# A change to a kernel

A Trainium2 kernel in raw Bass. Each change is traced through the code before it is run; then its result is given, and at the end why.

## The kernel

This version passes the check below. Parts that the changes do not touch are left out, as marked.

~~~python
import math
from contextlib import ExitStack
import concourse.bass as bass
from concourse import mybir
F32 = mybir.dt.float32
BF16 = mybir.dt.bfloat16
F16 = mybir.dt.float16
I32 = mybir.dt.int32
U32 = mybir.dt.uint32
ALU = mybir.AluOpType
ACT = mybir.ActivationFunctionType
AX = mybir.AxisListType.X
ds = bass.ds
N, D, E = 1250, 512, 20000
TP, NT = 125, 10
KC = D // 128
EC = E // TP
# ... lines 18 to 22 left out
class Sig:
    def __init__(self, nc, name):
        self.sem, self.base, self.count = nc.alloc_semaphore(name), 0, 0
    def up(self, k=1):
        self.count += k
        return self.sem, k
# ... lines 29 to 31 left out
    def now(self):
        return self.sem, self.count
# ... lines 34 to 44 left out
    def sb(self, name, shape, dt=F32):
        return self.enter_context(self.nc.sbuf_tensor(f"{name}_{self.k}", shape, dt))
# ... lines 47 to 60 left out
def row(t, i):
# ... lines 62 to 78 left out
class Norm:
# ... lines 80 to 113 left out
    def dve_load(self, k):
# ... lines 115 to 119 left out
        dve.tensor_scalar(self.rows(k), self.g.X[:, k, :], self.mv[:, k, 0:1], self.rs[:, k:k + 1],
                          ALU.subtract, ALU.mult).then_inc(*self.normed.up())
# ... lines 122 to 164 left out
def prepare(g, edges, x, src, dst, edge_attr, W_edge, att_edge, W0, b0):
    nc = g.nc
    dve, pe, pool, sp, act = nc.vector, nc.tensor, nc.gpsimd, nc.sync, nc.scalar
    NW, BATCH = N + 2, 8
    g.X = g.keep("x_res", [TP, NT, D])
    g.ident = g.keep("ident", [128, 128])
# ... lines 171 to 180 left out
    g.posi = edges.enter_context(nc.sbuf_tensor("edge_slots", [TP, EC], I32))
    g.PS = g.ctx.enter_context(nc.psum_tensor("psum", [128, 8, 512], F32))
    with Stage(g) as s:
# ... lines 184 to 192 left out
        ge, oh, cum = early(TP, NT + 1, EC), early(TP, NT, EC), early(TP, NT, EC)
# ... lines 194 to 207 left out
        L = [b[:, 0:BATCH * 128].rearrange("p (c n) -> p c n", n=128) for b in ring]
# ... lines 209 to 212 left out
        bb, di = s.sb("b", [TP, D]), s.sb("dinv", [TP, NT])
# ... lines 214 to 221 left out
        evac, one, mm, kept = s.sig("rows_made"), s.sig("onehots"), s.sig("summed"), s.sig("added")
# ... lines 223 to 226 left out
        sums, taken = s.sig("ct_rows_used"), s.sig("tile_added")
# ... lines 228 to 235 left out
        def sp_program():
# ... lines 237 to 243 left out
            sp.dma_start(bb[:], bcast(b0, TP)).then_inc(*consts.up(16))
# ... lines 245 to 266 left out
        def pool_program():
# ... lines 268 to 288 left out
            pool.tensor_copy(g.identb[:], g.ident[:]).then_inc(*p.up())
# ... lines 290 to 305 left out
        def pe_counts(j):
            u = j % 2
            pe.wait_ge(*target_hot.at(j + 1))
            for w, (a, b) in enumerate(SPANS):
                if j:
                    pe.wait_ge(*kept.at(3 * (j - 1) + w + 1))
# ... lines 312 to 362 left out
        def dve_positions():
# ... lines 364 to 368 left out
            for b in range(NT + 1):
                dve.tensor_scalar(ge[:, b, :], dstf[:], float(TP * b), None, ALU.is_ge).then_inc(*v.up())
            dve.wait_ge(*v.now())
            step(dve.tensor_tensor(oh, ge[:, 0:NT, :], ge[:, 1:NT + 1, :], ALU.subtract))
# ... lines 373 to 376 left out
            dve.tensor_tensor(cnt[:, 1:NT], cum[:, 1:NT, EC - 1], cum[:, 0:NT - 1, EC - 1],
                              ALU.subtract).then_inc(*v.up())
            dve.wait_ge(*v.now())
            dve.nop().then_inc(*counts.up())
            step(dve.tensor_reduce(pos[:], ge[:, 1:NT, :].rearrange("p b c -> p c b"), AX, ALU.add))
            dve.scalar_tensor_tensor(E8[:, :, 1], pos[:], -float(TP), dstf[:], ALU.mult, ALU.add).then_inc(*v.up())
            dve.wait_ge(*p.at(READY))
            dve.wait_ge(*summed.at(1))
            step(dve.tensor_scalar(tot[:], g.PS[0:TP, 5, 0:NT], 1.0, float(BLK - 1), ALU.max, ALU.add))
# ... lines 386 to 389 left out
            step(dve.tensor_tensor(off[:], cblk[:], nblk[:], ALU.subtract))
            step(dve.scalar_tensor_tensor(off[:], off[:], float(BLK), g.PS[0:TP, 4, 0:NT], ALU.mult, ALU.add))
            step(dve.tensor_scalar(off[:], off[:], -1.0, None, ALU.add))
            step(dve.tensor_tensor(off[:, 1:NT], off[:, 1:NT], cum[:, 0:NT - 1, EC - 1], ALU.subtract))
# ... lines 394 to 402 left out
            step(dve.scalar_tensor_tensor(pos[:], lowf[:], float(NB * CH), hif[:], ALU.mult, ALU.add))
            step(dve.tensor_copy(posi[:], pos[:]))
            step(dve.tensor_scalar(dnext[:], E8[:, :, 1], 1.0, None, ALU.add))
        def dve_edge_terms():
            step = Chain(dve, v)
            step(dve.memset(blkb[:], 0.0))
            for b in range(NT - 1):
                step(dve.scalar_tensor_tensor(blkb[:], blkf[:], cblk[:, b:b + 1], blkb[:], ALU.is_ge, ALU.add))
# ... lines 411 to 434 left out
        def dve_counts():
# ... lines 436 to 440 left out
            dve.wait_ge(*kept.at(3 * NB))
            dve.tensor_copy(g.deg[:, 0:1], C[:, 0, N:N + 1]).then_inc(*v.up())
            dve.tensor_tensor(g.deg[:, 1:NT], C[:, 1:NT, N], C[:, 0:NT - 1, N], ALU.subtract).then_inc(*v.up())
            dve.wait_ge(*v.now())
            dve.tensor_scalar(di[:], g.deg[:], 1.0, None, ALU.add).then_inc(*degree.up())
            for n in range(NT - 1, -1, -1):
                if n:
                    step(dve.tensor_tensor(C[:, n, 0:N], C[:, n, 0:N], C[:, n - 1, 0:N], ALU.subtract))
                own = C[:, n, n * TP:(n + 1) * TP]
                dve.tensor_tensor(own, own, g.ident[0:TP, 0:TP], ALU.add).then_inc(*counted.up())
# ... lines 451 to 460 left out
        def dve_place(i):
            u, cols = i % 2, slice(BATCH * i, BATCH * (i + 1))
            if i >= 2:
                dve.wait_ge(*sorted_.at(i - 1))
            dve.tensor_tensor(L[u], g.iota[0:TP, None, 0:128].to_broadcast([TP, BATCH, 128]),
                              lowf[:, cols, None].to_broadcast([TP, BATCH, 128]), ALU.is_equal).then_inc(*placed.up())
# ... lines 467 to 486 left out
        def dve_program():
# ... lines 488 to 494 left out
            for t in range(NT):
                if t in (0, 4, 8, 9):
                    dve.wait_ge(*sums.at({0: 1, 4: 2, 8: 3, 9: 4}[t]))
                dve.scalar_tensor_tensor(y[t % 2], g.PS[0:TP, t % 8, :], di[:, t:t + 1], bb[:], ALU.mult,
# ... lines 499 to 507 left out
        def act_totals(j):
            b = act.value_load(g.blk_tile[0:1, j:j + 1], min_val=0, max_val=NT - 1)
            for w, (x0, x1) in enumerate(SPANS):
                act.wait_ge(*mm.at(3 * j + w + 1))
                act.activation(row(C, b)[:, x0:x1], g.PS[0:TP, TOTAL + w, 0:x1 - x0], ACT.Copy).then_inc(*kept.up())
# ... lines 513 to 541 left out
class Aggregate:
    GROUPS = ((0, 4), (4, 8), (8, NT))
    LOADS = ((0, 0, 5), (0, 5, NT), (1, 0, NT), (2, 0, NT))
    def __init__(self, g, s, H):
        self.g, self.H = g, H
        self.ct = [s.sb(f"ag_ct{i}", [128, NT, (t1 - t0) * TP]) for i, (t0, t1) in enumerate(self.GROUPS)]
        self.loaded = [s.sig(f"counts_loaded{n}") for n in range(len(self.LOADS))]
        self.summed, self.taken = s.sig("ct_rows_used"), s.sig("tile_added")
    def sp_program(self):
        sp, CT = self.g.nc.sync, self.g.CT.rearrange("(k s) d -> s k d", s=128)
        for n, (i, k0, k1) in enumerate(self.LOADS):
            t0, t1 = self.GROUPS[i]
            sp.dma_start(self.ct[i][:, k0:k1, :], CT[:, k0:k1, t0 * TP:t1 * TP]).then_inc(*self.loaded[n].up(16))
    def pe_program(self, row_made):
        pe, g = self.g.nc.tensor, self.g
        for i, (t0, t1) in enumerate(self.GROUPS):
            for k in range(NT):
                if i == 0:
                    pe.wait_ge(*row_made(k))
                for n, load in enumerate(self.LOADS):
                    if load[0:2] == (i, k):
                        pe.wait_ge(*self.loaded[n].at(16))
                for t in range(t0, t1):
# ... lines 565 to 568 left out
                    if i == 2 and k == NT - 1:
                        ins.then_inc(*self.summed.up())
            if i < 2:
                ins.then_inc(*self.summed.up())
    def dve_sums(self, t):
        if t in (0, 4, 8, 9):
            self.g.nc.vector.wait_ge(*self.summed.at({0: 1, 4: 2, 8: 3, 9: 4}[t]))
        return self.g.PS[0:TP, t % 8, :]
class Router:
    def __init__(self, g, s, W_ap, b_ap, ne, **norm):
        self.g, self.s, self.ne, self.W_ap, self.b_ap = g, s, ne, W_ap, b_ap
# ... lines 580 to 585 stand in the diff
        self.chosen, self.listed = s.sig("slots_chosen"), s.sig("slots_turned")
        self.norm = Norm(g, s, **norm)
    def sp_program(self):
        sp = self.g.nc.sync
        sp.dma_start(self.Wt[:], self.W_ap).then_inc(*self.loaded.up(16))
        sp.dma_start(self.bb[:], bcast(self.b_ap, TP)).then_inc(*self.loaded.up(16))
    def pe_products(self, k, u, xT):
        pe, g = self.g.nc.tensor, self.g
        if k >= 2:
            pe.wait_ge(*self.out.at(k - 1))
        elif k == 0:
            pe.wait_ge(*self.loaded.at(32))
        for c in range(KC):
            ins = pe.matmul(g.PS[0:TP, 2 + u, 0:self.ne], xT[:, c, :], self.Wt[:, c, :],
                            start=(c == 0), stop=(c == KC - 1))
        ins.then_inc(*self.norm.used.up())
    def pe_logits(self):
        self.norm.pe_program(self.pe_products)
    def dve_take(self, k, u):
        dve = self.g.nc.vector
# ... lines 606 to 612 stand in the diff
        self.norm.dve_statistics()
        self.norm.dve_program(self.dve_take, beside)
        dve.wait_ge(*self.out.at(NT))
    def act_softmax(self):
        act = self.g.nc.scalar
        act.wait_ge(*self.shifted.at(1))
        act.activation(self.L[:], self.L[:], ACT.Exp).then_inc(*self.exped.up())
    def dve_softmax(self):
        dve, step, L, m = self.g.nc.vector, Chain(self.g.nc.vector, self.v), self.L, self.m
        full = [TP, NT, self.ne]
        step(dve.tensor_reduce(m[:], L[:], AX, ALU.max))
        dve.tensor_tensor(L[:], L[:], m[:, :, None].to_broadcast(full), ALU.subtract).then_inc(*self.shifted.up())
        dve.wait_ge(*self.exped.at(1))
        step(dve.tensor_reduce(m[:], L[:], AX, ALU.add))
        step(dve.reciprocal(m[:], m[:]))
        dve.tensor_tensor(L[:], L[:], m[:, :, None].to_broadcast(full), ALU.mult).then_inc(*self.v.up())
        dve.wait_ge(*self.v.now())
# ... lines 630 to 680 stand in the diff
    VALUES = 6
    def __init__(self, g, s, rt, count, keep, weights_room, places_room):
        self.g, self.rt, self.ne, self.keep_, self.half = g, rt, rt.ne, keep, count // 2
        ne, R = rt.ne, len(self.SHIFTS)
        self.WT = weights_room[:, 0:N].rearrange("p (b n) -> p b n", b=5)
        self.junk = weights_room[:, N:N + N // 2].bitcast(BF16)
        self.same, self.tri = s.sb("same_expert", [128, ne, 16], BF16), s.sb("before_in_tile", [TP, TP], BF16)
        self.ones = s.sb("ones_16", [TP, TP], BF16)
        self.part, self.lane = s.sb("lane_int", [128, 3], I32), s.sb("lane", [128, 5])
        self.steps = s.sb("lane_steps", [128, R], I32)
        self.base, self.next = s.sb("found_bits", [128, 1], I32), s.sb("next_bits", [128, 1], I32)
        self.bits, self.digit = s.sb("threshold", [128, 1], I32), s.sb("digit", [128, 1], I32)
# ... lines 693 to 695 left out
        self.first = s.sb("not_first_tile", [TP, 2 * ne, NT])
        self.tot, self.cum = s.sb("tile_sums", [TP, 2 * ne, NT]), s.sb("sums_before", [TP, 2 * ne, NT])
        self.pos, self.sel = s.sb("place", [TP, ne, NT]), s.sb("has_slot", [TP, ne, NT])
# ... lines 699 to 703 left out
        self.val = s.sb("slot_parts", [TP, NT, ne, self.VALUES], BF16)
        self.vals = s.sb("slot_parts_by_half", [TP, NT, ne, 2, self.VALUES], BF16)
        self.sw = s.sb("slot_w", [self.half, 2, ne])
        self.si, self.sj = s.sb("slot_i", [self.half, 2, ne], I32), s.sb("slot_j", [self.half, 2, ne], I32)
# ... lines 708 to 717 left out
    def dve_constants(self):
        dve, g, ne, step = self.g.nc.vector, self.g, self.ne, Chain(self.g.nc.vector, self.v)
        dve.memset(self.first[:], 1.0).then_inc(*self.v.up())
        dve.tensor_scalar(self.tri[:], g.iota_tp[0:TP, :], g.pcol[0:TP, 0:1], None, ALU.is_gt).then_inc(*self.v.up())
        step(dve.tensor_copy(self.part[:, 0:1], g.pcol[:]))
        dve.memset(self.first[:, :, 0:1], 0.0).then_inc(*self.v.up())
        dve.memset(self.ones[:], 1.0).then_inc(*self.v.up())
        dve.memset(self.base[:], 0).then_inc(*self.v.up())
        dve.tensor_single_scalar(self.part[:, 1:2], self.part[:, 0:1], 15, ALU.bitwise_and).then_inc(*self.v.up())
        step(dve.tensor_single_scalar(self.part[:, 0:1], self.part[:, 0:1], 4, ALU.logical_shift_right))
        dve.tensor_copy(self.lane[:, 0:2], self.part[:, 0:2]).then_inc(*self.v.up())
        step(dve.tensor_single_scalar(self.part[:, 2:3], self.part[:, 1:2], 3, ALU.bitwise_and))
        step(dve.tensor_copy(self.lane[:, 2:3], self.part[:, 2:3]))
        step(dve.tensor_scalar(self.lane[:, 3:4], self.lane[:, 2:3], 0.0, None, ALU.is_equal))
        for r, shift in enumerate(self.SHIFTS[:-1]):
            dve.tensor_scalar(self.steps[:, r:r + 1], self.lane[:, 1:2], float(1 << shift), None,
# ... lines 734 to 738 left out
        for h in range(2):
            dve.tensor_scalar(self.spare[:, h:h + 1], g.pcol[0:self.half, :], float(N + h * self.half), None,
                              ALU.add).then_inc(*self.v.up())
        for t in range(NT):
            dve.memset(self.val[:, t, :, 0:1], float(t)).then_inc(*self.v.up())
        dve.memset(self.val[:, :, :, 2:3], 1.0).then_inc(*self.v.up())
        step(dve.tensor_copy(self.val[:, :, :, 1], g.pcol[0:TP, 0:1, None].to_broadcast([TP, NT, ne])))
    def pe_program(self):
        pe, g, ne, R = self.g.nc.tensor, self.g, self.ne, len(self.SHIFTS)
        for t in range(NT):
            if t % 5 == 0:
                pe.wait_ge(*self.widened[t // 5].at(1))
            ins = pe.transpose(g.PS[:, t // 2, t % 2 * TP:(t % 2 + 1) * TP],
                               self.wide[:, t, :, :].rearrange("p e i -> p (e i)"), g.ident[0:TP, 0:TP])
# ... lines 753 to 759 left out
        pe.transpose(g.PS[0:TP, 6, 0:128], self.base[:].bitcast(F32).to_broadcast([128, TP]),
                     g.ident[:]).then_inc(*self.spread.up())
# ... lines 762 to 775 left out
    def act_program(self):
        act, g = self.g.nc.scalar, self.g
        act.wait_ge(*self.ready.at(1))
        act.activation(self.wide[:, 0:5], self.rt.L[:, 0:5, :, None].to_broadcast([TP, 5, self.ne, 16]),
                       ACT.Copy).then_inc(*self.widened[0].up())
        act.wait_ge(*self.turned.at(1))
        act.activation(self.WT[:, 0:2, :], g.PS[:, 0:2, 0:2 * TP], ACT.Copy).then_inc(*self.part_in.up())
    def dve_search(self):
        dve, g, v, SH = self.g.nc.vector, self.g, self.v, self.SHIFTS
        dve.wait_ge(*self.ready.at(1))
        dve.tensor_copy(self.wide[:, 5:NT], self.rt.L[:, 5:NT, :, None].to_broadcast([TP, 5, self.ne, 16])
                        ).then_inc(*self.widened[1].up())
        dve.wait_ge(*self.turned.at(2))
        dve.tensor_copy(self.WT[:, 2:5, :], g.PS[:, 2:5, 0:2 * TP]).then_inc(*v.up())
# ... lines 790 to 792 left out
        step = Chain(dve, v)
        for r, shift in enumerate(SH):
            last = r == len(SH) - 1
            step(dve.tensor_scalar(self.junk[:], self.WT[:].rearrange("p b n -> p (b n)"), self.bits[:].bitcast(F32),
                                   0.0, ALU.is_ge, ALU.add, accum_out=self.cnt[:]))
            dve.tensor_scalar(self.cond[:], self.cnt[:], float(self.keep_), self.lane[:, 3:4] if last else
                              self.lane[:, 4:5], ALU.is_ge, ALU.max).then_inc(*self.enough.up())
# ... lines 800 to 803 left out
            step(dve.tensor_scalar(self.digit[:], g.PS[:, 5, r:r + 1], -4.0 if last else -1.0,
                                   0.25 if last else float(1 << shift), ALU.add, ALU.mult))
# ... lines 806 to 809 left out
    def dve_parts(self):
        dve, L, step = self.g.nc.vector, self.rt.L, Chain(self.g.nc.vector, self.v)
        step(dve.tensor_copy(self.val[:, :, :, 3], L[:]))
        step(dve.tensor_tensor(self.rest[:], L[:], self.val[:, :, :, 3], ALU.subtract))
        step(dve.tensor_copy(self.val[:, :, :, 4], self.rest[:]))
        step(dve.tensor_tensor(self.rest[:], self.rest[:], self.val[:, :, :, 4], ALU.subtract))
        step(dve.tensor_copy(self.val[:, :, :, 5], self.rest[:]))
    def dve_places(self):
        dve, g, ne, L = self.g.nc.vector, self.g, self.ne, self.rt.L
        step, full, flat = Chain(dve, self.v), [TP, NT, self.ne], "p a b -> p (a b)"
# ... lines 820 to 822 left out
        dve.tensor_tensor(self.marks[:, 0], L[:], T, ALU.is_gt).then_inc(*self.v.up())
        step(dve.tensor_tensor(self.marks[:, 1], L[:], T, ALU.is_equal))
# ... lines 825 to 828 left out
        sums = [g.PS[0:TP, b, 0:2 * NT * ne].rearrange(by_expert, x=2, e=ne) for b in range(2)]
# ... lines 830 to 832 left out
        step(dve.tensor_tensor_scan(self.cum[:].rearrange(flat), self.first[:].rearrange(flat),
                                    self.tot[:].rearrange(flat), 0.0, ALU.mult, ALU.add))
        dve.tensor_scalar(self.need[:], cum[:, 0, :, NT - 1], -1.0, float(self.keep_), ALU.mult,
                          ALU.add).then_inc(*self.v.up())
        step(dve.tensor_tensor(self.tot[:], self.cum[:], self.tot[:], ALU.subtract))
# ... lines 838 to 847 left out
        dve.tensor_scalar(self.high[:, 0], pos, float(self.half) + 0.5, None, ALU.is_lt).then_inc(*self.v.up())
        step(dve.tensor_scalar(self.high[:, 1], pos, float(self.half) + 0.5, None, ALU.is_gt))
        for h in range(2):
            dve.tensor_tensor(self.vals[:, :, :, h, :], self.val[:], self.high[:, h, :, :, None].to_broadcast(
                [TP, NT, ne, self.VALUES]), ALU.mult).then_inc(*self.v.up())
        step(dve.scalar_tensor_tensor(self.pos[:], self.high[:, 1].rearrange("p t e -> p e t"), -float(self.half),
# ... lines 854 to 861 left out
        si, sj, sw = [a[:].rearrange("p h e -> p e h") for a in (self.si, self.sj, self.sw)]
        dve.tensor_scalar(self.sf[:], got[:, :, :, 2], -1.0, 1.0, ALU.mult, ALU.add).then_inc(*self.v.up())
        step(dve.tensor_copy(sw, got[:, :, :, 3]))
        step(dve.tensor_tensor(self.sf[:], self.sf[:], self.spare[:, None, :].to_broadcast([self.half, ne, 2]), ALU.mult))
        dve.tensor_tensor(sw, sw, got[:, :, :, 4], ALU.add).then_inc(*self.v.up())
        step(dve.scalar_tensor_tensor(self.sf[:], got[:, :, :, 0], float(TP), self.sf[:], ALU.mult, ALU.add))
        dve.tensor_tensor(sw, sw, got[:, :, :, 5], ALU.add).then_inc(*self.v.up())
        step(dve.tensor_tensor(sj, self.sf[:], got[:, :, :, 1], ALU.add))
        step(dve.tensor_scalar(si, sj, float(N - 1), None, ALU.min))
class Ranks:
    def __init__(self, s, ne):
        self.ne = ne
        self.cmp, self.low = s.sb("cmp", [TP, NT, ne, ne]), s.sb("low", [TP, ne, ne])
        self.rank, self.rank2 = s.sb("rank", [TP, NT, ne]), s.sb("rank2", [TP, NT, ne])
    def dve_program(self, dve, step, L):
        ne, cmp, low, rank, rank2 = self.ne, self.cmp, self.low, self.rank, self.rank2
# ... lines 878 to 881 left out
        other, own = L[:, :, None, :].to_broadcast(big), L[:, :, :, None].to_broadcast(big)
# ... lines 883 to 889 left out
class FoldAttention:
    def __init__(self, g, s, layers):
        self.g = g
        self.chunks = []
        for layer, (W, att_s, att_d, WA) in enumerate(layers):
# ... lines 895 to 899 left out
        self.att = [[s.sb(f"fold_att{k}{j}", [128, layer[0].shape[1]]) for j in range(2)]
                    for k, layer in enumerate(layers)]
# ... lines 902 to 904 left out
    def sp_vectors(self):
        sp = self.g.nc.sync
        for layer, (W, att_s, att_d, WA) in enumerate(self.layers):
# ... lines 908 to 914 left out
    def dve_chunk(self, n):
# ... lines 916 to 919 left out
        for j in range(2):
            for h in range(4):
                cols = slice(h * wide, (h + 1) * wide)
                if self.folded.count > self.folded.base:
# ... lines 924 to 927 left out
def ffn0(g, gate_w, gate_b, w1, b1, w2, b2, attention_weights):
# ... lines 929 to 932 left out
    SL = -(-CAP // 16) * 16
    HS, Q = SL // 2, HID // 512
    with Stage(g) as s:
# ... lines 936 to 939 left out
        rt = Router(g, s, gate_w.rearrange("(c p) e -> p c e", p=128), gate_b, NE, dram=g.XND)
# ... lines 941 to 943 left out
        xg, wo = [token_room[0:HS, u] for u in range(2)], [row_room[0:HS, u] for u in range(2)]
# ... lines 945 to 948 left out
        biases, kept = s.sig("biases_loaded"), s.sig("x_to_y")
# ... lines 950 to 952 left out
        mm1, mm2, ge = s.sig("up_done"), s.sig("down_done"), s.sig("activated")
# ... lines 954 to 985 left out
        def pool_gather(e):
            if e >= 2:
                pool.wait_ge(*tr.at(e - 1))
            for k in range(2):
                pool.indirect_dma_start(out=xg[e % 2][:, k, :], out_offset=None, in_=g.XND,
                                        in_offset=bass.IndirectOffsetOnAxis(ap=search.si[:, k, e:e + 1], axis=0)
                                        ).then_inc(*gathered[e % 2].up(16))
        def pool_records(c0, c1):
            for c in range(c0, c1):
                pool.indirect_dma_start(out=g.recd, out_offset=bass.IndirectOffsetOnAxis(ap=g.posi[:, c:c + 1], axis=0),
                                        in_=g.E8[:, c, :], in_offset=None).then_inc(*recorded.up(16))
        def pool_program():
# ... lines 998 to 1003 left out
            pool.wait_ge(*kept.at(32))
# ... lines 1005 to 1018 left out
        def pe_up(e, k):
            pe.wait_ge(*ld1[k].at(16 * (e + 1)))
            for m in range(4):
                if k == 0:
                    pe.wait_ge(*tc.at(e + 1))
                else:
                    pe.wait_ge(*ge.at(4 * Q * e + 4 * (k - 1) + m + 1))
# ... lines 1026 to 1029 left out
        def pe_down(e, k):
            pe.wait_ge(*ge.at(4 * Q * e + 4 * (k + 1)))
# ... lines 1032 to 1038 left out
        def pe_program():
            rt.pe_logits()
            pe.wait_ge(*biases.at(32))
            pe.transpose(g.PS[:, 7, 0:128], b1r[:], g.ident[:]).then_inc(*b1s.up())
# ... lines 1043 to 1082 left out
        def act_program():
# ... lines 1084 to 1087 left out
            for e in range(NE):
                for k in range(Q):
                    if Q * e + k >= 2:
                        act.wait_ge(*mm2.at(Q * e + k - 1))
                    for m in range(4):
                        act.wait_ge(*mm1.at(4 * Q * e + 4 * k + m + 1))
                        act.activation(hT[k % 2][:, m, :], g.PS[:, m, 0:SL], ACT.Gelu,
                                       bias=b1T[:, e, 4 * k + m:4 * k + m + 1]).then_inc(*ge.up())
# ... lines 1096 to 1110 left out
        def dve_program():
# ... lines 1112 to 1116 left out
            rank, L = rk.dve_program(dve, step, rt.L), rt.L
# ... lines 1118 to 1120 left out
            dve.tensor_tensor(L[:], L[:], rank[:], ALU.add).then_inc(*search.ready.up())
# ... lines 1122 to 1155 left out
    one, sel = s.sb(f"sel_one_{n}", [3 * n, n]), s.sb(f"sel_{n}", [3 * n, n, TP], BF16)
# ... lines 1157 to 1165 left out
def gnn1(g, W, bias, gamma, beta):
    NH, DH = 4, D // 4
# ... lines 1168 to 1179 left out
def gnn1_tables(g, s, ACC, AM, cst, constants_in, W, bias, gamma, beta, NH, DH):
# ... lines 1181 to 1187 left out
    targets_stored, kept = s.sig("records_loaded"), s.sig("tile_added")
# ... lines 1189 to 1229 left out
    def act_program():
# ... lines 1231 to 1237 left out
        for t in range(NT):
            u = t % 3
            act.wait_ge(*made.at(t + 1))
            if t >= 3:
                act.wait_ge(*stored[u].at(32 * (t // 3)))
                act.wait_ge(*kept.at(t - 2))
            act.activation(by_head(tb[u][:, 0:HW])[:, :, 0:DH], g.PS[0:TP, 2 + u, :].rearrange("p (h c) -> p h c", c=DH),
                           ACT.Copy).then_inc(*heads.up())
    def dve_program():
        step = Chain(dve, v)
# ... lines 1248 to 1253 left out
        for t in range(NT):
# ... lines 1255 to 1263 left out
            dve.tensor_copy(ACC[:, t, :], tb[u][:, 0:HW]).then_inc(*kept.up())
# ... lines 1265 to 1277 left out
def gnn1_blocks(g, s, ACC, AM, NH, DH):
# ... lines 1279 to 1298 left out
    step = Chain(dve, v)
# ... lines 1300 to 1313 left out
    def pool_program():
        for j in range(NB):
# ... lines 1316 to 1319 left out
            for c in range(CH):
                pool.indirect_dma_start(out=hg[j % RING][:, c, :], out_offset=None, in_=g.HT,
                                        in_offset=bass.IndirectOffsetOnAxis(
# ... lines 1323 to 1359 left out
    def dve_alpha(j):
# ... lines 1361 to 1367 left out
        dve.tensor_tensor(al[u][:], al[u][:], look[:, :, 1, :], ALU.subtract).then_inc(*alpha.up())
    def dve_add_sums(j, b):
# ... lines 1370 to 1374 left out
        for h in range(NH):
            cols = slice(h * (DH + 1), (h + 1) * (DH + 1))
# ... lines 1377 to 1384 left out
        tiles = {}
# ... lines 1386 to 1495 left out
        step = Chain(dve, v)
# ... lines 1497 to 1534 left out
def ffn1(g, Wr, br, W1, b1, W2, b2):
    nc = g.nc
    dve, pe, act, sp, pool = nc.vector, nc.tensor, nc.scalar, nc.sync, nc.gpsimd
    NE, F = W1.shape[0], W1.shape[2]
    FC = F // 128
    SB, YR = g.SB, 6
    with Stage(g) as s:
# ... lines 1542 to 1546 left out
        before, cum = s.sb("before", [TP, NE, NT]), s.sb("cum", [TP, NE, NT])
# ... lines 1548 to 1563 left out
        up, up_in, ht, relu = s.sig("up_done"), s.sig("bias_added"), s.sig("turned"), s.sig("activated")
# ... lines 1565 to 1567 left out
        rt = Router(g, s, Wr.rearrange("(c p) e -> p c e", p=128), br, NE, XT=XT, XN=XN)
# ... lines 1569 to 1588 left out
        def pool_program():
# ... lines 1590 to 1599 left out
            for t in range(NT):
                pool.indirect_dma_start(out=g.XS, out_offset=bass.IndirectOffsetOnAxis(ap=posi[:, t:t + 1], axis=0),
                                        in_=XN[:, t, :], in_offset=None).then_inc(*scattered.up(16))
            for u in range(2):
                pool.wait_ge(*stored[u].at(16 * ((SB + 1 - u) // 2)))
            for t in range(NT):
                if t >= YR:
                    pool.wait_ge(*added.at(t - YR + 1))
                pool.indirect_dma_start(out=yt[t % YR][:], out_offset=None, in_=g.YS,
                                        in_offset=bass.IndirectOffsetOnAxis(ap=posi[:, t:t + 1], axis=0)
# ... lines 1610 to 1681 left out
        def dve_places():
            step = Chain(dve, rt.v)
            L = rt.L
# ... lines 1685 to 1688 left out
            dve.tensor_tensor(top[:], top[:], top[:], ALU.subtract).then_inc(*shifted.up())
# ... lines 1690 to 1718 left out
        def dve_up(j):
# ... lines 1720 to 1724 left out
            dve.tensor_tensor(h[u][:], g.PS[:, 2 + u, 0:F], row(b1b, e), ALU.add).then_inc(*up_in.up())
        def dve_down(j):
# ... lines 1727 to 1731 left out
            dve.tensor_tensor(y[u][:], g.PS[:, 6 + u, :], row(b2b, e), ALU.add).then_inc(*down_in.up())
# ... lines 1733 to 1752 left out
def gnn2(g, W1, b1, W2, b2, fcW, fcb):
# ... lines 1754 to 1757 left out
    PS = g.PS
# ... lines 1759 to 1762 left out
    with Stage(g) as s:
# ... lines 1764 to 1766 left out
        ct, psum, RD = [MKF[:, u, :] for u in range(3)], MKF[0:TP, 3, :], MKF[:, 4, :]
# ... lines 1768 to 1779 left out
        mask_in, kept, x_in = s.sig("mask_loaded"), s.sig("x_to_y"), s.sig("y_to_x")
        as_rows, as_copied, as_stored = s.sig("as_rows"), s.sig("as_rows_copied"), s.sig("as_rows_stored")
        as_spread = [s.sig(f"as_row_spread{h}") for h in range(NH)]
        cols, cols_in = s.sig("as_columns"), s.sig("as_columns_copied")
# ... lines 1784 to 1832 left out
        def pool_spread_head(l, h):
# ... lines 1834 to 1839 left out
            for j in range(2):
                row = 8 + 2 * h + j
                pool.dma_start(RR[2 * (h % 2) + j][:], bcast(g.ROWS[row, :], 128)).then_inc(*ab_in[h % 2].up(16))
# ... lines 1843 to 1888 left out
        def pe_columns(l):
# ... lines 1890 to 1892 left out
            ins.then_inc(*cols.up())
        def pe_ab(l, h):
# ... lines 1895 to 1898 left out
            pe.transpose(PS[0:2 * NT, 0, 0:TP], AB[:, h, :, :].rearrange("p j t -> p (j t)"),
                         g.ident[0:TP, 0:TP]).then_inc(*abT.up())
# ... lines 1901 to 1928 left out
        def pe_rden(i):
# ... lines 1930 to 1932 left out
            pe.transpose(PS[0:NT, 6, 0:TP], den[:], g.ident[0:TP, 0:TP]).then_inc(*rdT.up())
# ... lines 1934 to 1980 left out
        def pe_program():
# ... lines 1982 to 1984 left out
            pe.transpose(PS[:, 2, 0:2 * C8], br[:], g.ident[0:2 * C8, 0:2 * C8]).then_inc(*bT.up())
# ... lines 1986 to 2033 left out
        def act_attention(l):
            if l == 0:
                act.wait_ge(*kept.at(32))
                act.wait_ge(*bc_in.at(1))
            first, end = l * HK, (l + 1) * HK
# ... lines 2039 to 2064 left out
        def dve_max(l):
            step = Chain(dve, v)
            dve.wait_ge(*cols.at(l + 1))
# ... lines 2068 to 2115 left out
        def dve_attention(l):
            first, end = l * HK, (l + 1) * HK
# ... lines 2118 to 2155 left out
def ffn2(g, ahead, gfc1, gfc1_b, gfc2, gfc2_b, W1, b1, W2, b2, ln_g, ln_b, tW1, tb1, tW2, tb2, tg, tb):
    nc = g.nc
    dve, pe, act, sp, pool = nc.vector, nc.tensor, nc.scalar, nc.sync, nc.gpsimd
    NE, F = tb1.shape
    FC = F // 128
    GP, UP = 3 * KC, 3 * FC
    full = [TP, NT, D]
    with Stage(g) as s:
# ... lines 2164 to 2168 left out
        t1, t2 = s.sb("t1", [128, NE, KC * F]), s.sb("t2", [128, NE, FC * D])
# ... lines 2170 to 2182 left out
        up, relu = s.sig("up_done"), s.sig("activated")
# ... lines 2184 to 2268 left out
        def act_program():
# ... lines 2270 to 2285 left out
            for i, (t0, t1) in enumerate(groups):
                act.wait_ge(*var.at(i + 1))
                act.activation(rs[:, t0:t1], rs[:, t0:t1], ACT.Sqrt).then_inc(*root.up())
# ... lines 2289 to 2303 left out
        def dve_norm_vectors():
            step = Chain(dve, v)
            dve.wait_ge(*vectors.now())
            dve.tensor_tensor(tl[:], tl[:], l8[:], ALU.subtract).then_inc(*summed.up())
# ... lines 2308 to 2310 left out
        def dve_merge():
# ... lines 2312 to 2317 left out
            dve.tensor_scalar(gd[:], g.ident[0:NE, 0:NE], gc[:, 0:1], None, ALU.mult).then_inc(*gate_ready.up())
# ... lines 2319 to 2322 left out
            for f in range(FC):
                part = slice(f * 128, (f + 1) * 128)
                for e in range(NE):
                    other = t1[:, e, :].rearrange("p (c n) -> p c n", n=F)[:, :, part]
                    step(dve.scalar_tensor_tensor(w1[:, :, part], other, gb[:, e:e + 1], w1[:, :, part], ALU.mult,
# ... lines 2328 to 2333 left out
        def dve_group(i, t0, t1):
            step = Chain(dve, v)
            for t in range(t0, t1):
# ... lines 2337 to 2339 left out
            for t in range(t0, t1):
                dve.bn_aggr(mv[:, t, :], st[:, t, :]).then_inc(*v.up())
            dve.wait_ge(*v.now())
            dve.tensor_scalar(rs[:, t0:t1], mv[:, t0:t1, 1], EPS, None, ALU.add).then_inc(*var.up())
            dve.wait_ge(*root.at(i + 1))
            step(dve.reciprocal(rs[:, t0:t1], rs[:, t0:t1]))
            dve.scalar_tensor_tensor(nb[:, t0:t1], mv[:, t0:t1, 0], -1.0, rs[:, t0:t1], ALU.mult,
                                     ALU.mult).then_inc(*ready.up())
        def dve_finish(i, t0, t1):
            for t in range(t0, t1):
# ... lines 2350 to 2372 left out
def gnn3(g, out, Wt, bias, gamma, beta):
# ... lines 2374 to 2376 left out
    with Stage(g) as s:
        S, H = s.sb("S", full), s.sb("H", full)
# ... lines 2379 to 2384 left out
        done, kept = s.sig("tiles_done"), s.sig("x_to_out")
        norm, ag = Norm(g, s), Aggregate(g, s, H)
        def sp_program():
            sp.dma_start(cst[:, 0, :], bcast(bias, 128)).then_inc(*bias_in.up(16))
            ag.sp_program()
            for k, w in enumerate((gamma, beta)):
                sp.dma_start(cst[:, 1 + k, :], bcast(w, 128)).then_inc(*vectors.up(16))
            rows = out.rearrange("(t p) d -> p t d", p=TP)
            for i, (t0, t1) in enumerate(ag.GROUPS):
                sp.wait_ge(*done.at(i + 1))
                dma_rows(sp, rows[:, t0:t1, :], g.X[:, t0:t1, :], kept)
# ... lines 2396 to 2409 left out
        def act_program():
            norm.act_program()
            for i, (t0, t1) in enumerate(ag.GROUPS):
                act.wait_ge(*var.at(i + 1))
                act.activation(rs[:, t0:t1], rs[:, t0:t1], ACT.Sqrt).then_inc(*root.up())
# ... lines 2415 to 2422 left out
        def dve_group(i, t0, t1):
            step = Chain(dve, v)
            for t in range(t0, t1):
                dve.tensor_tensor(y[:, t - t0, :], ag.dve_sums(t), H[:, t, :], ALU.subtract).then_inc(*ag.taken.up())
            dve.wait_ge(*ag.taken.now())
            for t in range(t0, t1):
# ... lines 2429 to 2431 left out
            for t in range(t0, t1):
                dve.bn_stats(st[:, t, :], S[:, t, :]).then_inc(*v.up())
            dve.wait_ge(*v.now())
            for t in range(t0, t1):
                dve.bn_aggr(mv[:, t, :], st[:, t, :]).then_inc(*v.up())
            dve.wait_ge(*v.now())
            dve.tensor_scalar(rs[:, t0:t1], mv[:, t0:t1, 1], EPS, None, ALU.add).then_inc(*var.up())
            dve.wait_ge(*root.at(i + 1))
            step(dve.reciprocal(rs[:, t0:t1], rs[:, t0:t1]))
            for t in range(t0, t1):
                dve.tensor_scalar(S[:, t, :], S[:, t, :], mv[:, t, 0:1], rs[:, t:t + 1], ALU.subtract,
                                  ALU.mult).then_inc(*v.up())
            dve.wait_ge(*v.now())
            some = [TP, t1 - t0, D]
            if i == 0:
                dve.wait_ge(*vectors.at(32))
            step(dve.tensor_tensor(S[:, t0:t1, :], S[:, t0:t1, :], cst[0:TP, 1:2, :].to_broadcast(some), ALU.mult))
            dve.wait_ge(*beta_in.at(1))
            step(dve.tensor_tensor(g.X[:, t0:t1, :], g.X[:, t0:t1, :], S[:, t0:t1, :], ALU.add))
            dve.nop().then_inc(*done.up())
            for t in range(t0, t1):
                tile_statistics(g, t)
        def dve_program():
# ... lines 2455 to 2465 left out
            for i, (t0, t1) in enumerate(ag.GROUPS):
                dve_group(i, t0, t1)
# ... lines 2468 to 2472 left out
def ffn3(g, out, Wr, br, Wu, bu, Wd, bd):
    nc = g.nc
    dve, pe, act, sp, pool = nc.vector, nc.tensor, nc.scalar, nc.sync, nc.gpsimd
    NE, F = Wd.shape[0], Wd.shape[1]
    NG = Wu.shape[0]
    GS = NE // NG
    K = N // NE
    SL = -(-K // 8) * 8
    FM, FR = -(-F // 128), F % 128
    SG = GS * SL
    rows = [128] * (FM - 1) + [FR]
    with Stage(g) as s:
# ... lines 2485 to 2487 left out
        WDn = [s.sb(f"wd{k}", [128, FM, D]) for k in range(GS)]
        place = [slice(64 * (k % 2), 64 * (k % 2) + SL) for k in range(GS)]
# ... lines 2490 to 2492 left out
        rt = Router(g, s, Wr.rearrange("(c p) e -> p c e", p=128), br, NE, dram=g.XND, by="pool",
                    XN=XN)
        rt.slots(SL, K)
        xg, xgT = XN[0:SL, 0:GS, :], s.sb("xgT", [128, KC, SG])
        hT = XN_all[:, GS:2 * GS, :].rearrange("p a d -> p (a d)")[:, 0:FM * SG].rearrange("p (m n) -> p m n", m=FM)
        wo = g.X[0:SL, 0:2 * GS, :]
        kept, listed, gathered = g.sigs["x_to_out"], s.sig("slots_listed"), s.sig("gathered0")
        lu = [s.sig(f"w1_loaded{u}") for u in range(2)]
        lb, bT, b_in = s.sig("biases_loaded"), s.sig("b1_turned"), s.sig("b1_copied")
        lw = [s.sig(f"w2_loaded{k}") for k in range(GS)]
# ... lines 2503 to 2520 left out
        def sp_program():
# ... lines 2522 to 2525 left out
            for i in range(NG):
# ... lines 2527 to 2530 left out
                for k in range(GS if i + 1 < NG else GS - 2):
                    if i:
                        sp.wait_ge(*md.at(GS // 2 * (i - 1) + k // 2 + 1))
                    sp_down(k, GS * i + k, 0, FM, lw[k])
            sp.wait_ge(*md.at(GS // 2 * (NG - 1)))
            for j, (m0, m1) in enumerate(PARTS):
                for k in (GS - 2, GS - 1):
                    sp_down(k, GS * (NG - 1) + k, m0, m1, last_pair[j])
            sp.wait_ge(*scattered.at(16 * NE))
        def pool_gather(i):
            if i:
                pool.wait_ge(*tr.at(i))
# ... lines 2543 to 2549 stand in the diff
            pool.wait_ge(*listed.at(1))
            for u in range(2):
                pool.wait_ge(*rt.norm.stored[u].now())
            pool_gather(0)
            pool_gather(1)
            pool.wait_ge(*kept.now())
            for i in range(NG):
                if i + 2 < NG:
                    pool_gather(i + 2)
                for k in range(GS):
                    pool_scatter(GS * i + k)
        def pool_scatter(e):
            pool.wait_ge(*ev.at(e + 1))
# ... lines 2563 to 2569 stand in the diff
            if i:
                pe.wait_ge(*sl.at(FM * i))
            else:
                pe.wait_ge(*listed.at(1))
            for c in range(KC):
                for k in range(GS):
                    ins = pe.transpose(g.PS[:, c // 2, (c % 2) * SG + k * SL:(c % 2) * SG + (k + 1) * SL],
                                       xg[:, k, c * 128:(c + 1) * 128], g.ident[0:SL, 0:SL])
            ins.then_inc(*tr.up())
        def pe_up(i):
            pe.wait_ge(*tc.at(i + 1))
            pe.wait_ge(*lu[i % 2].at(16 * (i // 2 + 1)))
# ... lines 2582 to 2588 left out
        def pe_down(i):
            pe.wait_ge(*sl.at(FM * (i + 1)))
            for pair in range(GS // 2):
                ks = (2 * pair, 2 * pair + 1)
                for k in ks:
                    e = GS * i + k
                    if i:
                        pe.wait_ge(*ev.at(e - GS + 1))
                    pe.matmul(g.PS[place[k], 4 + k, :], g.ident[0:NE, e:e + 1].to_broadcast([NE, SL]), bd_rows[:],
                              start=True, stop=False)
                pieces = PARTS if ks[1] == NE - 1 - GS * i else ((0, FM),)
                for j, (m0, m1) in enumerate(pieces):
                    if len(pieces) > 1:
                        pe.wait_ge(*last_pair[j].at(last_pair[j].count - last_pair[j].base))
# ... lines 2603 to 2605 left out
                    for m in range(m0, m1):
                        for k in ks:
                            ins = pe.matmul(g.PS[place[k], 4 + k, :], hT[0:rows[m], m, k * SL:(k + 1) * SL],
                                            WDn[k][0:rows[m], m, :], start=False, stop=(m == FM - 1))
                ins.then_inc(*md.up())
        def pe_program():
            rt.pe_logits()
            pe.wait_ge(*lb.at(48))
            pe.transpose(g.PS[:, 6, 0:NG * (FM - 1)], bur[:], g.ident[0:NG * (FM - 1), 0:NG * (FM - 1)])
            pe.transpose(g.PS[0:FR, 7, 0:NG], bul[:], g.ident[0:NG, 0:NG]).then_inc(*bT.up())
# ... lines 2616 to 2623 left out
        def act_program():
# ... lines 2625 to 2627 left out
            for i in range(NG):
                if i:
                    act.wait_ge(*md.at(GS // 2 * i))
# ... lines 2631 to 2634 left out
        def dve_program():
# ... lines 2636 to 2642 left out
            dve.wait_ge(*kept.now())
# ... lines 2644 to 2648 left out
                dve_rows(i)
        def dve_tokens(i):
            dve.wait_ge(*tr.at(i + 1))
            if i:
                dve.wait_ge(*mu.at(FM * i))
            dve.tensor_copy(xgT[:].rearrange("p (b c) n -> p b (c n)", b=2),
                            g.PS[:, 0:2, 0:2 * SG]).then_inc(*tc.up())
        def dve_rows(i):
            for k in range(GS):
                e = GS * i + k
                row = wo[:, e % (2 * GS), :]
# ... lines 2660 to 2666 stand in the diff
        pe_program()
        act_program()
        dve_program()
def program(nc, A, out):
    with ExitStack() as ctx:
        g = Env(nc, ctx)
        def dram(name, shape, dt=F32):
            return nc.dram_tensor(name, shape, dt, kind="Internal").ap()
        g.recd = dram("recd", (NB * BLK, 8))
        g.XND, g.YP = dram("XND", (N, D)), dram("Y", (N + N // 4, D))
        g.Y = g.YP[0:N, :]
# ... lines 2678 to 2686 left out
        g.blk_tile = g.keep("blk_tile", [1, NB], I32)
        g.srcidx = g.keep("srcidx", [128, NB * CH], I32)
# ... lines 2689 to 2746 left out
~~~

## The check

Each version is built for the chip and then run in the instruction-level simulator with its race detector on. The run must end, and the outputs must be finite and agree with the reference within bounds. A version can fail by a data race, a semaphore race, a deadlock, NaN or inf, wrong values, a read of memory that it has not written, or a refusal by the build. The simulator fills memory that was never written with NaN and refuses most reads of bytes that still belong to an earlier tile. The race detector takes semaphore waits and drains, with what follows from them, as order. Queue order serves between TensorE's matmuls and transposes, except in the row-tile case below; on another engine it does not order a compute instruction's write after an earlier compute instruction's read, whatever the distance. It also counts as data races, when nothing orders them, two engines on one PSUM bank and 32-partition quadrant, reads included; two matmuls from different row tiles of one tiling mode into one bank and quadrant; and two Pool instructions in which different Q7 cores both read or both write the same 16 partitions, the cores being counted from each operand's start partition. A wait on an engine's compute instruction covers its earlier compute instructions. Most reads of SBUF or PSUM bytes last written under another tensor's name are refused, padding included.

## Change 1, to the kernel above

~~~diff
--- before.py
+++ after.py
@@ -580,6 +580,7 @@
         self.Wt, self.bb = s.sb("router_w", [128, KC, ne]), s.sb("router_b", [TP, ne])
         self.L, self.m = s.sb("logits", [TP, NT, ne]), s.sb("sm_m", [TP, NT])
         self.v = s.sig("dve_steps")
+        self.at = list(range(NT))
         self.loaded, self.out = s.sig("router_loaded"), s.sig("logits_out")
         self.shifted, self.exped = s.sig("logits_shifted"), s.sig("logits_exped")
         self.weights, self.turned = s.sig("weights_ready"), s.sig("weights_turned")
@@ -606,7 +607,7 @@
         if k == 0:
             dve.wait_ge(*self.loaded.at(32))
         dve.wait_ge(*self.norm.used.at(k + 1))
-        dve.tensor_tensor(self.L[:, k, :], self.g.PS[0:TP, 2 + u, 0:self.ne], self.bb[:],
+        dve.tensor_tensor(self.L[:, self.at[k], :], self.g.PS[0:TP, 2 + u, 0:self.ne], self.bb[:],
                           ALU.add).then_inc(*self.out.up())
     def dve_logits(self, beside=None):
         dve = self.g.nc.vector
@@ -630,51 +631,58 @@
     def slots(self, count, keep):
         s, ne = self.s, self.ne
         self.count, self.kept = count, keep
-        self.parts = -(-count // 128)
-        self.part = count // self.parts
-        self.WT = s.sb("weights_by_expert", [ne, N])
-        self.ix = s.sb("top_index", [ne, count], U32)
-        self.val, self.idf = s.sb("slot_value", [ne, count]), s.sb("slot_token", [ne, count])
-        self.sw = s.sb("slot_w", [self.part, self.parts, ne])
-        self.si = s.sb("slot_i", [self.part, self.parts, ne], I32)
+        self.at = [2 * (t % (NT // 2)) + t // (NT // 2) for t in range(NT)]
+        self.WT = s.sb("weights_by_expert", [2 * ne, N // 2])[:]
+        self.ix = s.sb("top_index", [2 * ne, count], U32)
+        self.val, self.idf = s.sb("half_value", [2 * ne, count]), s.sb("half_token", [2 * ne, count])
+        self.rval, self.rid = s.sb("turned_value", [2 * ne, count]), s.sb("turned_token", [2 * ne, count])
+        self.ge, self.diff = s.sb("first_half", [count, ne]), s.sb("between_halves", [count, ne])
+        self.sw, self.si = s.sb("slot_w", [count, ne]), s.sb("slot_i", [count, ne], I32)
     def pe_slots(self):
         pe, g, ne = self.g.nc.tensor, self.g, self.ne
         pe.wait_ge(*self.weights.at(1))
-        for t in range(NT):
-            ins = pe.transpose(g.PS[0:ne, t // 4, (t % 4) * TP:(t % 4 + 1) * TP], self.L[:, t, :],
-                               g.ident[0:TP, 0:TP])
+        for j in range(NT // 2):
+            ins = pe.transpose(g.PS[0:2 * ne, j // 4, (j % 4) * TP:(j % 4 + 1) * TP],
+                               self.L[:, 2 * j:2 * j + 2, :].rearrange("p a e -> p (a e)"), g.ident[0:TP, 0:TP])
         ins.then_inc(*self.turned.up())
         pe.wait_ge(*self.chosen.at(1))
-        for k in range(self.parts):
-            cols = slice(k * self.part, (k + 1) * self.part)
-            pe.transpose(g.PS[0:self.part, 0, k * 128:k * 128 + ne], self.val[:, cols], g.ident[0:ne, 0:ne])
-            ins = pe.transpose(g.PS[0:self.part, 1, k * 128:k * 128 + ne], self.idf[:, cols], g.ident[0:ne, 0:ne])
+        for k, (first, second) in enumerate(((self.val, self.rval), (self.idf, self.rid))):
+            pe.transpose(g.PS[0:self.count, k, 0:ne], first[0:ne, :], g.ident[0:ne, 0:ne])
+            ins = pe.transpose(g.PS[0:self.count, 2 + k, 0:ne], second[ne:2 * ne, :],
+                               g.ident[ne:2 * ne, ne:2 * ne])
         ins.then_inc(*self.listed.up())
     def dve_slots(self):
         dve, step, g, ne, v = self.g.nc.vector, Chain(self.g.nc.vector, self.v), self.g, self.ne, self.v
-        WT, ix, val, idf = self.WT, self.ix, self.val, self.idf
+        WT, ix, val, idf, n = self.WT, self.ix, self.val, self.idf, self.kept
         dve.nop().then_inc(*self.weights.up())
         dve.wait_ge(*self.turned.at(1))
-        for k in range(3):
-            n = min(4, NT - 4 * k) * TP
-            dve.tensor_copy(WT[:, 4 * k * TP:4 * k * TP + n], g.PS[0:ne, k, 0:n]).then_inc(*v.up())
+        dve.tensor_copy(WT[:, 0:4 * TP], g.PS[0:2 * ne, 0, 0:4 * TP]).then_inc(*v.up())
+        dve.tensor_copy(WT[:, 4 * TP:5 * TP], g.PS[0:2 * ne, 1, 0:TP]).then_inc(*v.up())
         dve.wait_ge(*v.now())
         for i in range(self.count // 8):
             eight = slice(8 * i, 8 * i + 8)
-            step(dve.max(val[:, eight], WT[:]))
-            dve.max_index(ix[:, eight], val[:, eight], WT[:]).then_inc(*v.up())
+            step(dve.max(val[:, eight], WT))
+            dve.max_index(ix[:, eight], val[:, eight], WT).then_inc(*v.up())
             dve.wait_ge(*v.now())
             if i + 1 < self.count // 8:
-                step(dve.match_replace(WT[:], val[:, eight], WT[:], -2.0))
+                step(dve.match_replace(WT, val[:, eight], WT, -2.0))
+        dve.tensor_copy(self.rval[ne:2 * ne, 0:n], val[ne:2 * ne, n - 1::-1]).then_inc(*v.up())
+        dve.tensor_copy(self.rval[ne:2 * ne, n:], val[ne:2 * ne, n:]).then_inc(*v.up())
         step(dve.tensor_copy(idf[:], ix[:]))
-        step(dve.tensor_scalar(val[:], val[:], 0.0, None, ALU.max))
-        if self.kept < self.count:
-            step(dve.memset(val[:, self.kept:self.count], 0.0))
+        dve.tensor_scalar(self.rid[ne:2 * ne, 0:n], idf[ne:2 * ne, n - 1::-1], float(N // 2), None,
+                          ALU.add).then_inc(*v.up())
+        dve.tensor_scalar(self.rid[ne:2 * ne, n:], idf[ne:2 * ne, n:], float(N // 2), None, ALU.add).then_inc(*v.up())
+        dve.wait_ge(*v.now())
         dve.nop().then_inc(*self.chosen.up())
         dve.wait_ge(*self.listed.at(1))
-        for k in range(self.parts):
-            dve.tensor_copy(self.sw[:, k, :], g.PS[0:self.part, 0, k * 128:k * 128 + ne]).then_inc(*v.up())
-            dve.tensor_copy(self.si[:, k, :], g.PS[0:self.part, 1, k * 128:k * 128 + ne]).then_inc(*v.up())
+        (v0, v1), (t0, t1) = [[g.PS[0:self.count, k + 2 * h, 0:ne] for h in range(2)] for k in range(2)]
+        dve.tensor_copy(self.sw[:], v1).then_inc(*v.up())
+        step(dve.tensor_copy(self.diff[:], t1))
+        dve.tensor_tensor(self.ge[:], v0, self.sw[:], ALU.is_ge).then_inc(*v.up())
+        step(dve.tensor_tensor(self.diff[:], t0, self.diff[:], ALU.subtract))
+        dve.tensor_tensor(self.sw[:], v0, self.sw[:], ALU.max).then_inc(*v.up())
+        step(dve.tensor_tensor(self.diff[:], self.diff[:], self.ge[:], ALU.mult))
+        dve.tensor_tensor(self.si[:], t1, self.diff[:], ALU.add).then_inc(*v.up())
         dve.wait_ge(*v.now())
 class Search:
     SHIFTS = (26, 22, 18, 14, 10, 6, 2, 0)
@@ -2543,7 +2551,7 @@
             for k in range(GS):
                 e = GS * i + k
                 pool.indirect_dma_start(out=xg[:, k, :], out_offset=None, in_=g.XND,
-                                        in_offset=bass.IndirectOffsetOnAxis(ap=rt.si[:, 0, e:e + 1], axis=0)
+                                        in_offset=bass.IndirectOffsetOnAxis(ap=rt.si[:, e:e + 1], axis=0)
                                         ).then_inc(*gathered.up(16))
         def pool_program():
             rt.norm.store(pool)
@@ -2563,7 +2571,7 @@
             if e:
                 pool.wait_ge(*scattered.at(16 * e))
             pool.indirect_dma_start(out=out, out_offset=bass.IndirectOffsetOnAxis(
-                ap=rt.si[:, 0, e:e + 1], axis=0), in_=wo[:, e % (2 * GS), :], in_offset=None,
+                ap=rt.si[0:K, e:e + 1], axis=0), in_=wo[0:K, e % (2 * GS), :], in_offset=None,
                 compute_op=ALU.add).then_inc(*scattered.up(16))
         def pe_tokens(i):
             pe.wait_ge(*gathered.at(16 * GS * (i + 1)))
@@ -2660,7 +2668,7 @@
                 dve.wait_ge(*md.at(GS // 2 * i + k // 2 + 1))
                 if e >= 2 * GS:
                     dve.wait_ge(*scattered.at(16 * (e - 2 * GS + 1)))
-                dve.tensor_scalar(row, g.PS[place[k], 4 + k, :], rt.sw[:, 0, e:e + 1], None,
+                dve.tensor_scalar(row, g.PS[place[k], 4 + k, :], rt.sw[:, e:e + 1], None,
                                   ALU.mult).then_inc(*ev.up())
         sp_program()
         pool_program()
~~~

### Trace

1. The diff in order, without judgement.
   - `Router.__init__`: `self.at`, the identity list.
   - `dve_take`: writes L tile `at[k]` instead of tile k; reads bank 2+u.
   - `slots`: `at` permuted; WT becomes [2ne, N/2]; ix, val, idf get 2ne rows; new rval, rid, ge, diff; sw, si become [count, ne].
   - `pe_slots`: five paired transposes into banks 0 and 1; then four transposes into banks 0, 2, 1, 3.
   - `dve_slots`: two evacuations, the rounds on 2ne rows, reversed copies, a merge; the clamp and the zeroing of padding go.
   - ffn3: gather, scatter and row scaling use the 2-D si and sw; the scatter takes K rows.

2. Sizes. `place` ends at 64+SL on odd k, so SL is at most 64. The NE line takes its value from an input not printed. NE=32 fits: K=1250//32=39, SL=40, 2ne=64. Partition starts `ne` are then 32, a legal start. NE=16 would give SL=80 and break `place` already. NE=32 is taken for the rest, with that reservation.

3. Does `at` permute properly? `2*(t%5)+t//5`: t=0→0, t=4→8, t=5→1, t=7→5, t=9→9. All ten places are hit once, so every L tile is written before softmax. `rt.slots` runs before the programs are emitted, so `dve_take` sees this list; other Routers keep the identity. Softmax works per token over the last axis and does not care about tile order. No name clash: `at` as a method belongs to Sig.

4. Paired transposes. j=0 reads tiles at places 0 and 1, tokens of tiles 0 and 5; j=2 reads places 4, 5, tiles 2 and 7; j=4 reads 8, 9, tiles 4 and 9. "p a e -> p (a e)" is contiguous, 64 columns. Output rows 0:32 hold tile j, rows 32:64 tile 5+j. j=0..3 fill bank 0 columns 0:500, j=4 bank 1 columns 0:125. The two copies fill WT 0:500 and 500:625, all 625 columns. Column c is token c in the first half, 625+c in the second.

5. The rounds: five rounds of 8 over 625 values give 40 sorted values per half. Each `max` is waited for before `max_index`, and `v.now()` is waited for before `match_replace` rewrites WT. WT is now an access pattern and is passed as one. Softmax values are nonnegative and 625 exceeds 40, so -2.0 is never picked; the removed clamp had nothing to change here.

6. Is the merge the top 39? `rval[0:39]` is the second list reversed, so slot i compares A[i] with B[38-i]. The larger of each such pair, over two descending lists, is exactly the top 39 of the union. Slot 0 compares A[0] with B[38]; slot 19, A[19] with B[19]; slot 38, A[38] with B[0]. Tokens are distinct, since each list entry occurs in one slot only. Slot 39 compares A[39] with B[39], a valid id whose weight is no longer zero.

7. Does slot 39 leak? It is gathered (id in 0..1249) and scaled, but the scatter takes `si[0:K]` and `wo[0:K]`, rows 0:39. So nothing of it reaches `out`, and the Trainium skill's demand for unique indices within one accumulating scatter is met by step 6. `scattered.up(16)` is unchanged; 39 rows still end at a full 16.

8. Unwritten bytes? rval and rid rows 0:32 are never written. The reader is `second[ne:2*ne, :]`, rows 32:64 only. Columns 0:39 and 39:40 are both written on those rows. `first[0:ne]` reads val and idf, fully written. `n - 1::-1` with n=39 names 38 down to 0, 39 elements, matching 0:39. The negative step is a read in SBUF; the Trainium skill's conditions for faster modes name a step of -1, so it is an encodable step. Whether the builder's slicing takes it is not printed.

9. Waits around these. The two rval copies count on v; `step(idf copy)` waits on both. The two rid writes are followed by `wait_ge(v.now())`, then the nop raises `chosen`. PE waits `chosen` before reading. Closed.

10. Row tiles. `first` contracts rows 0:32, `second` rows 32:64, different row tiles of one mode. Banks: first 0 and 1, second 2 and 3. No bank is shared between them, which is the clause of the Trainium skill's PSUM page on row tiles. The identity slice [32:64, 32:64] starts at the same partition as its partner and is an identity. Output M=40 sits in rows 0:40, below the 125 available.

11. Older users of those banks. Bank 3 was last written by `pe_products` k=9 and read by `dve_take`; `dve_logits` waits `out.at(NT)`, and PE waits `weights`, raised after. Banks 0 and 1 were evacuated before `chosen`. Later PE work waits on stage `listed` or `gathered`, which come after `dve_slots`; the line raising it is left out, but its place is unchanged. The bias transposes use banks 6 and 7.

12. The final DVE block. The comprehension gives v0=bank 0, v1=bank 2, t0=bank 1, t1=bank 3, matching the PE. sw copy, then the diff copy waited: both landed. `ge` reads v0 and sw; the waited subtract covers it before `max` rewrites sw. `step(diff*ge)` is waited before `si` reads diff. Each instruction has one PSUM input at most. `si = t1+(t0-t1)*ge` is exact in fp32 and converts to int32. The last wait covers sw and si.

13. Consumers. `si[:, e:e+1]` is [40, 1] for 40 gathered rows; `sw[:, e:e+1]` is [40, 1] against `place[k]` of 40 rows. Space falls: WT drops from 5000 to 2500 bytes per partition against under 700 added.

14. Weighing. The riskiest new access is the pair of transposes from rows 32:64 beside those from rows 0:32; separate banks 0/1 and 2/3 close it. What stays open is NE and the negative slice in the builder. No printed line leads to a failure, so the forecast is a pass.

Verdict before the run: it passes the check (chance of passing: 84 in 100).

### Result

The version passed the check. It also gave the right result on a Trainium2 chip.

## Why change 1 passed

A near version failed with a data race:

~~~text
PsumBankConflict: PSUM bank conflict (core 0): PE WRITE(psum) and the earlier PE WRITE(psum) both use PSUM bank 0, partitions 0-31, and nothing orders them: the earlier instruction is PE instruction #5937 and engine PE is only synchronized with PE instructions through #5936. PSUM collision: two Tensor Engine matmuls from different row tiles (stationary operands at SBUF partitions 0 and 32, tiling mode 32x128) write the same PSUM bank quadrant (partitions 0-39 and 0-39) without ordering. The PE array runs different row tiles of one tiling mode concurrently; on trn2 this is NRT error 1004 (PSUM_COLLISION) at 4 or more fp32 columns per matmul and silently wrong sums at 1-2 columns.
[cut]
~~~

From that version to this one:

~~~diff
--- before.py
+++ after.py
@@ -649,5 +649,5 @@
         for k, (first, second) in enumerate(((self.val, self.rval), (self.idf, self.rid))):
             pe.transpose(g.PS[0:self.count, k, 0:ne], first[0:ne, :], g.ident[0:ne, 0:ne])
-            ins = pe.transpose(g.PS[0:self.count, k, 128:128 + ne], second[ne:2 * ne, :],
+            ins = pe.transpose(g.PS[0:self.count, 2 + k, 0:ne], second[ne:2 * ne, :],
                                g.ident[ne:2 * ne, ne:2 * ne])
         ins.then_inc(*self.listed.up())
@@ -676,5 +676,5 @@
         dve.nop().then_inc(*self.chosen.up())
         dve.wait_ge(*self.listed.at(1))
-        (v0, v1), (t0, t1) = [[g.PS[0:self.count, k, 128 * h:128 * h + ne] for h in range(2)] for k in range(2)]
+        (v0, v1), (t0, t1) = [[g.PS[0:self.count, k + 2 * h, 0:ne] for h in range(2)] for k in range(2)]
         dve.tensor_copy(self.sw[:], v1).then_inc(*v.up())
         step(dve.tensor_copy(self.diff[:], t1))
~~~

The change transposes two row ranges of the slot lists so that the slots lie on partitions. `first[0:ne, :]` starts at SBUF partition 0 and `second[ne:2 * ne, :]` at partition 32, so the two transposes use different row tiles of one tiling mode, with no wait between them.

The rule comes from the PSUM page of the Trainium skill and from the check: different row tiles of one tiling mode must not write one bank and quadrant unordered, and TensorE queue order does not serve there.

The line that holds it is `ins = pe.transpose(g.PS[0:self.count, 2 + k, 0:ne], second[ne:2 * ne, :],`. The first-half lists go to banks 0 and 1, the second-half lists to banks 2 and 3, and no bank is shared.

The near version wrote `g.PS[0:self.count, k, 128:128 + ne]`: other columns, same bank. Its message names bank 0, stationary operands at partitions 0 and 32, mode 32x128, and outputs on partitions 0-39. That fits the pair for `k` = 0, `self.val` and `self.rval`. Disjoint columns do not help, because the conflict is counted by bank and quadrant.

The DVE unpacking `g.PS[0:self.count, k + 2 * h, 0:ne]` follows the move, so v0, v1, t0, t1 read banks 0, 2, 1, 3. DVE reads them after `self.listed`, raised by the last transpose.

The trace in hindsight. The forecast was right. Step 10 decided it: it named the two row tiles and checked that banks 0/1 and 2/3 are disjoint, the exact point where the near version fails.

One side figure in step 10 is false: "below the 125 available". `g.PS` is allocated as `[128, 8, 512]`, so 128 partitions are available; the 40 rows fit either way.

Step 2 assumed NE = 32. The near version's message supports it, with the second operand at partition 32 and outputs on partitions 0-39. The pass settles that the builder takes the slice `n - 1::-1`, left open in step 8.

Step 9 relied on `Chain`, whose body is not printed, and step 11 on left-out lines for the stage's `listed`; the pass found no race there.

To carry over. When a change makes TensorE transposes or matmuls of one tiling mode read operands from different 32-partition row ranges without a wait between them, check that they write different PSUM banks or quadrants; disjoint columns of one bank are not enough.
